# A change to a kernel

A Trainium2 kernel in raw Bass. Each change is traced through the code before it is run; then its result is given, and at the end why.

## The inputs

From the reference program:

~~~python
kernel_name = 'mk_adaln_d1_jaxref_r4_1663d6'
~~~

The reference program's inputs, by name, type and shape:

~~~text
L0_attn_hidden_states: float32 [2, 2048, 512]
L0_attn_in_proj_w: float32 [2048, 512]
L0_attn_conv_w: float32 [1024, 1, 4]
L0_attn_conv_b: float32 [1024]
L0_attn_x_proj_w: float32 [160, 1024]
L0_attn_dt_proj_w: float32 [1024, 128]
L0_attn_dt_proj_b: float32 [1024]
L0_attn_A_log: float32 [1024, 16]
L0_attn_D: float32 [1024]
L0_attn_out_proj_w: float32 [512, 1024]
L0_ffn_factors: float32 [8, 512, 512]
L0_ffn_bias: float32 [512]
L0_c: float32 [2, 512]
L0_wmod: float32 [512, 3072]
~~~

## The kernel

This version passes the check below. Parts that the changes do not touch are left out, as marked.

~~~python
from contextlib import ExitStack
import itertools
import math
import concourse.bass as bass
from concourse import mybir
F32 = mybir.dt.float32
ALU = mybir.AluOpType
ACT = mybir.ActivationFunctionType
P = 128
BATCH, SEQ, DIM = 2, 2048, 512
E, N, TAPS, RANK_DT = 1024, 16, 4, 128
RANK = 8
EPS = 1e-5
ROWS = 256
LB = ROWS // P
CHUNKS = BATCH * SEQ // ROWS
KD = DIM // P
KE = E // P
PAIRS = KE // 2
UNITS = N * PAIRS
STEPS = UNITS // 2
BANKS = 3
QUAD = 4
QUADS = UNITS // QUAD
UB_RING = 3
# ... lines 26 to 37 left out
U_PAIRS = 3
H_TILES, Z_TILES = 3, 3
DT_PAIRS = 5
EVERY_POOL = (2, 2, 2, 1) * PAIRS
FIRST_POOL = (2, 2, 1, 1, 2, 1, 1, 1, 1, 1, 1, 1, 1, 1, 1, 1)
FOLD_POOL = (2, 2, 1, 1, 1, 1, 2, 1, 2, 2, 2, 1, 2, 2, 1, 1)
PER = CHUNKS // BATCH
POOLED = FIRST_POOL + FOLD_POOL + EVERY_POOL * (CHUNKS - 2)
FINAL = CHUNKS - 1
CONV_B, DT_B, SKIP, A_AT = TAPS, TAPS + 1, TAPS + 2, TAPS + 3
CHAN = A_AT + N
SA, CA, SB, CB = range(4)
STAGED = [0, 1, 3, 4, 2, 5]
HALVES = 2
MODS = 6
# ... lines 53 to 58 stand in the diff
def parts(unit):
    return unit // N, unit % N
def quad_of(unit):
    return unit // QUAD, unit % QUAD
def closes_pair(quad):
    return quad % (N // QUAD) == N // QUAD - 1
def on_pool(quad):
    return range(POOLED[quad]) if closes_pair(quad) else range(QUAD - POOLED[quad], QUAD)
def on_dve(unit):
    quad, i = quad_of(unit)
    return i not in on_pool(quad)
def ends_pool(unit):
    quad, i = quad_of(unit)
# ... lines 72 to 78 left out
ALL_UNITS = range(UNITS * CHUNKS)
# ... lines 80 to 82 left out
def seam_count(c):
    return c - c // PER
def seamed_count(quad):
    c, g = quad // QUADS, quad % QUADS
    return QUADS * (seam_count(c) - 1) + g + 1
def products_after(unit):
    return DVE_COUNT[unit]
def carries_after(unit):
    return CARRIED_COUNT[unit]
def bank_table():
    banks = []
    for unit in ALL_UNITS:
        banks.append(unit if unit < BANKS else banks[FREED[unit - BANKS]])
    return banks
def slot_table():
    slots, slot = [], 0
    for k in POOLED:
        if slot + k > P_RING:
            slot = 0
        slots.append(slot)
        slot += k
    return slots
FIRST_SLOT = slot_table()
def slots_of(quad):
    return range(FIRST_SLOT[quad], FIRST_SLOT[quad] + POOLED[quad])
def turned_before(quad):
    before = quad - 1
    while before >= 0 and set(slots_of(quad)).isdisjoint(slots_of(before)):
        before -= 1
    return before + 1
def build(nc, x, win_m, xp_t, dt_t, wo_t, chan, cond_t, wmod, factors, bias, out):
    x_rows = x.rearrange("b (n t p) d -> b n p t d", t=LB, p=P)
    out_rows = out.rearrange("b (n t p) d -> b n p t d", t=LB, p=P)
# ... lines 116 to 123 left out
    with ExitStack() as ctx:
        def sb(name, shape):
            return ctx.enter_context(nc.sbuf_tensor(name, shape, F32))
        def bank(name):
            return ctx.enter_context(nc.psum_tensor(name, [P, 512], F32))
        def sem(name):
            return ctx.enter_context(nc.semaphore(name))
        win_h = [sb(f"win_h{i}", [P, KD, P]) for i in range(H_TILES)]
        win_z = [sb(f"win_z{i}", [P, KD, P]) for i in range(Z_TILES)]
        xp = sb("xp", [P, KE, RANK_DT + 2 * N])
        dtw = sb("dtw", [P, E])
        wo = sb("wo", [P, KE, DIM])
        ffn = sb("ffn", [P, KD, DIM])
        ident = sb("ident", [P, P])
        ch = sb("ch", [P, KE, CHAN])
        conv = sb("conv", [P, KE, TAPS + 1])
        tap_diag = sb("tap_diag", [P, len(PE_TAPS), KE, P])
        decay_rate = sb("decay_rate", [P, KE, N])
        mods = sb("mods", [P, 4, KD, BATCH])
# ... lines 143 to 149 stand in the diff
        pre_z = sb("pre_z", [P, 2 * 2 * (TAPS - 1 + ROWS)])
        pre = [pre_z[:, i * 2 * (TAPS - 1 + ROWS):(i + 1) * 2 * (TAPS - 1 + ROWS)].rearrange("p (j r) -> p j r", j=2)
               for i in range(2)]
        hist = [sb(f"hist{i}", [P, KE, TAPS - 1]) for i in range(BATCH)]
        tanh_s = sb("tanh_s", [P, 512])
        hc = sb("hc", [P, KE, ROWS])
        dtr = tanh_s[:, 0:ROWS]
        bc_s = tanh_s[0:2 * N, ROWS:2 * ROWS]
        stat_a = sb("stat_a", [P, LB, 6])
        mv_a = sb("mv_a", [P, LB, 2])
        nrm_a = sb("nrm_a", [P, 2, LB])
        dt = sb("dt", [P, DT_PAIRS, 2, ROWS])
        u = sb("u", [P, U_PAIRS, 2, ROWS])
        b_all = sb("b_all", [P, N, ROWS])
        c_all = sb("c_all", [P, N, ROWS])
        ub = sb("ub", [P, UB_RING, QUAD, 2, ROWS])
# ... lines 166 to 174 stand in the diff
        z2 = pre_z[:, 0:LB * DIM].rearrange("p (t d) -> p t d", t=LB)
        stat_c = sb("stat_c", [P, LB, 6])
        mv_c = sb("mv_c", [P, LB, 2])
        nrm_c = sb("nrm_c", [P, 2, LB])
        warm = sb("warm", [P, 1])
        mod_row = [hc[0:BATCH, 2 * j:2 * j + 2, :].rearrange("p k r -> p (k r)") for j in range(2)]
        spare = [hT[i][:, :, :].rearrange("p k r -> p (k r)").rearrange("p (t d) -> p t d", t=2) for i in range(H_RING)]
        mod_row += [spare[2][0:BATCH, j, :] for j in range(2)]
# ... lines 183 to 185 left out
        bias_gate = dt[0:BATCH, DT_PAIRS - 1, :, :].rearrange("p j r -> p (j r)")
        cond_all = xc[:, :, :].rearrange("p t d -> p (t d)").rearrange("p (k b q) -> p k b q", k=KD, b=BATCH)
        decay = [bank(f"decay{i}") for i in range(BANKS)]
        y_bank = bank("y_bank")
        bank_a = [bank(f"bank_a{i}") for i in range(2)]
        bank_c = [bank(f"bank_c{i}") for i in range(2)]
        ub_made, decay_made, scanned = sem("ub_made"), sem("decay_made"), sem("scanned")
# ... lines 193 to 199 stand in the diff
        c_full = [sem(f"c_full{i}") for i in range(2)]
        c_free = [sem(f"c_free{i}") for i in range(2)]
        xa_loaded, bn_a, stats_a, norm_a, z_a = sem("xa_loaded"), sem("bn_a"), sem("stats_a"), sem("norm_a"), sem("z_a")
        pre_made, tap_done, tapped, diag_made, tanh_h_made, skip_made = sem("pre_made"), sem("tap_done"), sem("tapped"), sem("diag_made"), sem("tanh_h_made"), sem("skip_made")
        pair_read = sem("pair_read")
        dt_made, u_made = sem("dt_made"), sem("u_made")
        h_loaded = [sem(f"h_loaded{i}") for i in range(H_TILES)]
        z_loaded = [sem(f"z_loaded{i}") for i in range(Z_TILES)]
        h_used, z_used = sem("h_used"), sem("z_used")
        bc_stored, h_copied = sem("bc_stored"), sem("h_copied")
        b_loaded = [sem(f"b_loaded{i}") for i in range(2)]
        c_loaded = [sem(f"c_loaded{i}") for i in range(2)]
        fac_added = sem("fac_added")
        ffn_loaded, bias_loaded, ffn_stored = sem("ffn_loaded"), sem("bias_loaded"), sem("ffn_stored")
        wo_scaled, ffn_scaled = sem("wo_scaled"), sem("ffn_scaled")
        wo_kept, wo_stored, ffn_kept, bias_gated = sem("wo_kept"), sem("wo_stored"), sem("ffn_kept"), sem("bias_gated")
        xc_loaded, bn_c, stats_c, norm_c, z_c = sem("xc_loaded"), sem("bn_c"), sem("stats_c"), sem("norm_c"), sem("z_c")
        tanh_g_made, out_stored = sem("tanh_g_made"), sem("out_stored")
        small_loaded, xp_loaded, wo_loaded = sem("small_loaded"), sem("xp_loaded"), sem("wo_loaded")
        stage_loaded = [sem(f"stage_loaded{i}") for i in range(2)]
        stage_used = [sem(f"stage_used{i}") for i in range(2)]
        consts_made, rate_exp, cond_tanh, prep = sem("consts_made"), sem("rate_exp"), sem("cond_tanh"), sem("prep")
        bias_scaled, mods_copied, mods_turned = sem("bias_scaled"), sem("mods_copied"), sem("mods_turned")
        b_spread, b_first, c_first = sem("b_spread"), sem("b_first"), sem("c_first")
        u_first, ub_first = sem("u_first"), sem("ub_first")
        sums_out, norm_l, shift_l, z_l, h2_made = sem("sums_out"), sem("norm_l"), sem("shift_l"), sem("z_l"), sem("h2_made")
        mods_made, rows_abs, rows_sign, rows_made, ident_set = sem("mods_made"), sem("rows_abs"), sem("rows_sign"), sem("rows_made"), sem("ident_set")
# ... lines 227 to 230 left out
        def rows_of(view, c):
            return view[c // PER, c % PER]
        def wait_u(eng, pairs):
            if pairs == 1:
                eng.wait_ge(u_first, 1)
            else:
                wait(eng, u_made, pairs - 1)
# ... lines 238 to 241 left out
        def _(sp):
# ... lines 243 to 246 left out
            def store_bc(c, par):
                sp.wait_ge(a_free[1], A_FREES * c + 4)
                sp.dma_start(bc_dram[par].rearrange("i (n r) -> (i n) r", n=N), bc_s[:, :]).then_inc(bc_stored, 16)
            def load_b(c, par, h):
                if c:
                    sp.wait_ge(ub_made, QUADS * c - 2 * (1 - h) - 1)
                    wait(sp, column_made, SEAM_COLUMNS * seam_count(c - 1))
# ... lines 254 to 256 left out
                sp.dma_start(b_all[:, n0:n0 + N // 2, :].rearrange("p n r -> p (n r)"), src).then_inc(b_loaded[h], 16)
            def load_c(c, par, h):
                if c:
                    sp.wait_ge(multiplied, products_after(UNITS * c - (1 if h else N // 2 + 1)))
                    sp.wait_ge(pooled, QUADS * c - 2 * (1 - h))
# ... lines 262 to 276 left out
            def load_z(c, m):
# ... lines 278 to 286 left out
                sp.dma_start(win_z[i % Z_TILES][:, :, :], win_m[KE + m]).then_inc(z_loaded[i % Z_TILES], 16)
# ... lines 288 to 305 left out
            def load_quad(dst, i, at, loaded):
                src = bc_dram[0, i:i + 1, at * QUAD * ROWS:(at + 1) * QUAD * ROWS].to_broadcast([P, QUAD * ROWS])
                sp.dma_start(dst[:, at * QUAD:(at + 1) * QUAD, :].rearrange("p n r -> p (n r)"), src).then_inc(loaded, 16)
# ... lines 309 to 328 left out
            def load_xc(c):
                if c == 0:
                    sp.wait_ge(ffn_scaled, HALVES)
                wait(sp, out_stored, 16 * c)
# ... lines 333 to 337 left out
            def one_round(c, par, la, lc):
# ... lines 339 to 353 left out
                if c == PER + 1:
                    sp.wait_ge(c_full[0], C_JOBS * PER)
                    sp.wait_ge(c_full[1], C_JOBS * PER)
# ... lines 357 to 359 left out
                if la is not None:
# ... lines 361 to 368 left out
                    if c == 0:
                        sp.wait_ge(rows_made, 2 * BATCH)
                        for b in range(BATCH):
# ... lines 372 to 374 left out
                    if c == PER:
                        sp.wait_ge(c_full[0], C_JOBS * (PER - 1) + 5)
                        sp.wait_ge(c_full[1], C_JOBS * (PER - 1) + 5)
# ... lines 378 to 380 left out
                    store_bc(c + 1, 1 - par)
                    load_b(c + 1, 1 - par, 0)
                if la is not None:
                    load_b(c + 1, 1 - par, 1)
                load_z(c, 3)
                if la is not None:
                    load_c(c + 1, 1 - par, 0)
                for m in (4, 5, 6):
                    load_z(c, m)
            def store_out(c):
                for t in range(LB):
# ... lines 392 to 397 left out
            for t in range(LB):
                sp.wait_ge(c_free[t], c_jobs + 2)
                sp.dma_start(rows_of(out_rows, FINAL)[:, t, :], xc[:, t, :]).then_inc(out_stored, 16)
            sp.wait_ge(out_stored, 16 * (CHUNKS + 1))
            sp.wait_ge(bc_stored, 16 * CHUNKS)
        @block.gpsimd
        def _(pool):
            pool.memset(ident[:, :], 1.0).then_inc(ident_set, 1)
# ... lines 406 to 416 stand in the diff
            def deviations(c, mv, nrm, done, normed, used):
                pool.wait_ge(done, c + 1)
                wait(pool, used, c)
                pool.tensor_tensor(nrm[:, 0, :], mv[:, :, 1], small[:, 1, :], ALU.add).then_inc(normed, 1)
                pool.wait_ge(normed, NORMS * c + 1)
                pool.tensor_tensor(nrm[:, 0, :], nrm[:, 0, :], small[:, 0, :], ALU.pow).then_inc(normed, 1)
            def norm_before(c):
                deviations(c, mv_a, nrm_a, stats_a, norm_a, z_a)
            def norm_after(c):
                deviations(c, mv_c, nrm_c, stats_c, norm_c, z_c)
            def make_u(c, q):
                pair, k = PAIRS * c + q, slice(2 * q, 2 * q + 2)
# ... lines 429 to 445 stand in the diff
                if n == 0 or quad == 1:
                    wait_u(pool, PAIRS * c + q + 1)
                if quad == N // QUAD:
                    pool.wait_ge(b_first, 16)
                if q == 0 and n % (N // 2) == 0 or quad == 1:
                    pool.wait_ge(b_loaded[2 * n // N], 16 * c + 16)
                wait(pool, scanned, QUAD * (quad - UB_RING + 1))
                pool.tensor_tensor(ub[:, slot, :, :, :],
                                   u[:, (PAIRS * c + q) % U_PAIRS, :, :].unsqueeze(1).to_broadcast([P, QUAD, 2, ROWS]),
                                   b_all[:, n:n + QUAD, :].unsqueeze(2).to_broadcast([P, QUAD, 2, ROWS]),
                                   ALU.mult).then_inc(ub_made, 1)
            def multiply_c(quad):
                c, g = quad // QUADS, quad % QUADS
                n = QUAD * g % N
                if quad == 0:
                    pool.wait_ge(c_first, 16)
                elif g < N // QUAD:
                    pool.wait_ge(c_loaded[2 * n // N], 16 * c + 16)
                last = QUAD * quad + on_pool(quad)[-1]
                pool.wait_ge(scanned, last + 1)
                pool.wait_ge(carried, carries_after(last))
                k, slot, n = POOLED[quad], FIRST_SLOT[quad], n + on_pool(quad)[0]
                part = state_p[:, slot:slot + k, :, :]
                pool.tensor_tensor(part, part, c_all[:, n:n + k, :].unsqueeze(2).to_broadcast([P, k, 2, ROWS]),
                                   ALU.mult).then_inc(pooled, 1)
            def add_factor(r):
                pool.wait_ge(ffn_loaded, 16)
                wait(pool, fac_added, 16 * (r - 1))
                pool.dma_start(ffn[:, :, :], fac_v[r], accum_op=ALU.add).then_inc(fac_added, 16)
            def keep_wo(i):
                if i == 0:
                    pool.wait_ge(wo_loaded, 16)
                    pool.wait_ge(rows_made, BATCH)
                wait(pool, wo_stored, 16 * i)
                pool.tensor_tensor(spare[2], wo[:, 2 * i:2 * i + 2, :], ga[:, 1:2, :].to_broadcast([P, 2, DIM]),
                                   ALU.mult).then_inc(wo_kept, 1)
            def scale_wo(i):
                pool.wait_ge(wo_kept, i + 1)
                part = wo[:, 2 * i:2 * i + 2, :]
                pool.tensor_tensor(part, part, ga[:, 0:1, :].to_broadcast([P, 2, DIM]), ALU.mult).then_inc(wo_scaled, 1)
            def keep_ffn(i):
                if i == 0:
                    pool.wait_ge(fac_added, 16 * (RANK - 1))
                    pool.wait_ge(rows_made, 2 * BATCH)
                    pool.wait_ge(c_full[1], 2)
                wait(pool, ffn_stored, 16 * i)
                pool.tensor_tensor(spare[0], ffn[:, 2 * i:2 * i + 2, :], gb[:, 1:2, :].to_broadcast([P, 2, DIM]),
                                   ALU.mult).then_inc(ffn_kept, 1)
            def scale_ffn(i):
                pool.wait_ge(ffn_kept, i + 1)
                part = ffn[:, 2 * i:2 * i + 2, :]
                pool.tensor_tensor(part, part, gb[:, 0:1, :].to_broadcast([P, 2, DIM]), ALU.mult).then_inc(ffn_scaled, 1)
            def make_diagonals():
                pool.wait_ge(prep, 3)
                pool.wait_ge(consts_made, 1)
                for i, k in enumerate(PE_TAPS):
                    pool.tensor_tensor(tap_diag[:, i, :, :], ident[:, :].unsqueeze(1).to_broadcast([P, KE, P]),
                                       conv[:, :, k:k + 1].to_broadcast([P, KE, P]), ALU.mult).then_inc(diag_made, 1)
# ... lines 504 to 507 left out
            def one_round(c, par, la, lc):
                for g in range(QUADS):
                    quad = QUADS * c + g
# ... lines 511 to 514 left out
                    if lc is not None and g == 9:
                        norm_after(c - 1)
                    if quad + UB_RING - 1 < QUADS * CHUNKS:
                        make_ub(quad + UB_RING - 1)
                    if la is not None and (c + 1) % PER and g == 14:
                        add_column(c + 1, slice(0, 1), 1, slice(0, N // 2))
                    if c % PER and g == 0:
                        add_column(c, slice(0, 1), 2, slice(N // 2, N))
                    if c % PER and g == 2:
                        add_column(c, slice(1, 2), 3)
                    if c % PER and g == 6:
                        add_column(c, slice(2, 4), 5)
# ... lines 527 to 541 left out
                    if la is not None and g == 12:
                        make_u(c + 1, 0)
                    if la is not None and (c + 1) % PER and g == 13:
                        carry_seam(c + 1, 0)
                    if c % PER and g == 4:
                        carry_seam(c, 1)
            rounds(one_round)
            for t in range(LB):
                pool.wait_ge(stats_c, FINAL + 1 + t)
                if t == 0:
                    pool.wait_ge(z_c, FINAL)
                pool.tensor_tensor(nrm_c[:, 0, t:t + 1], mv_c[:, t, 1:2], small[:, 1, 0:1], ALU.add).then_inc(norm_l, 1)
                pool.wait_ge(norm_l, 2 * t + 1)
                pool.tensor_tensor(nrm_c[:, 0, t:t + 1], nrm_c[:, 0, t:t + 1], small[:, 0, 0:1], ALU.pow).then_inc(norm_l, 1)
        @block.scalar
        def _(act):
# ... lines 558 to 591 stand in the diff
                    last = act.activation(dst[:, t, :], src[:, t, :], ACT.Identity,
                                          bias=nrm[:, 1, t:t + 1], scale=nrm[:, 0, t:t + 1])
                last.then_inc(done, 1)
            def modulate(src, dst, j, b, shift, scale):
                for i in range(2):
                    k = 2 * j + i
                    last = act.activation(dst[:, k, :], src[:, i * ROWS:(i + 1) * ROWS], ACT.Identity,
                                          bias=mods[:, shift, k, b:b + 1], scale=mods[:, scale, k, b:b + 1])
# ... lines 600 to 602 left out
            def modulate_before(c, j):
# ... lines 604 to 607 left out
                modulate(bank_a[j], hT[c % H_RING], j, c // PER, SA, CA).then_inc(a_free[j], 1)
            def copy_h(c, q):
                i, bk = q % 2, h_lane(c, q)
                h = bk[:, :].rearrange("p (j r) -> p j r", j=2)
                pair = slice(2 * q, 2 * q + 2)
# ... lines 613 to 616 left out
                wait(act, tapped, PAIRS * c + q - 1)
                step = 3 * (PAIRS * c + q)
                act.activation(pre[i][:, :, 0:TAPS - 1], hist[c // PER][:, pair, :], ACT.Copy).then_inc(h_copied, 1)
                act.activation(pre[i][:, :, TAPS - 1:], h, ACT.Copy).then_inc(h_copied, 1)
                act.wait_ge(h_copied, step + 1)
                act.activation(hist[c // PER][:, pair, :], h[:, :, ROWS - TAPS + 1:], ACT.Copy).then_inc(h_copied, 1)
                act.wait_ge(h_copied, step + 3)
                for j in range(2):
                    e = 2 * q + j
                    last = act.activation(h[:, j, :], h[:, j, :], ACT.Identity,
                                          bias=conv[:, e, TAPS:TAPS + 1], scale=conv[:, e, TAPS - 1:TAPS])
# ... lines 628 to 635 left out
            def skip(c, q):
                pair = PAIRS * c + q
                act.wait_ge(a_free[q % 2], A_FREES * c + 2 + q // 2)
                wait(act, skip_turned, pair - 1)
                for j in range(2):
                    e = 2 * q + j
                    last = act.activation(skipped[:, q % 2, j, :], hc[:, e, :], ACT.Identity, scale=ch[:, e, SKIP:SKIP + 1])
                last.then_inc(skip_made, 1)
            def copy_y(pair):
                c, q = pair // PAIRS, pair % PAIRS
                act.wait_ge(turned_p, N // QUAD * (pair + 1))
                act.wait_ge(turned_d, products_after(N * (pair + 1) - 1))
                if pair == 0:
# ... lines 649 to 653 left out
                act.activation(y_rows[:, :, 2 * q * P:2 * (q + 1) * P], y_bank[:, :].rearrange("p (t e) -> p t e", t=LB),
                               ACT.Copy).then_inc(y_copied, 1)
            def copy_dt(c):
                act.wait_ge(a_full[0], A_JOBS[0] * c + 4)
                act.activation(dtr[:, :], bank_a[0][:, 0:ROWS], ACT.Copy).then_inc(a_free[0], 1)
            def copy_bc(c):
                act.wait_ge(a_full[1], A_JOBS[1] * c + 4)
                wait(act, bc_stored, 16 * c)
                act.activation(bc_s[:, :], bank_a[1][0:2 * N, 0:ROWS], ACT.Copy).then_inc(a_free[1], 1)
            def soft_dt(c, q):
                pair = PAIRS * c + q
                act.wait_ge(a_full[q % 2], A_JOBS[q % 2] * c + 5 + q // 2)
                if pair == DT_PAIRS - 1:
                    act.wait_ge(bias_scaled, 1)
                wait_u(act, pair - DT_PAIRS + 1)
                wait(act, decay_made, N * (pair - DT_PAIRS + 1))
                for j in range(2):
                    e, src = 2 * q + j, bank_a[q % 2][:, j * ROWS:(j + 1) * ROWS]
                    last = act.activation(dt[:, pair % DT_PAIRS, j, :], src, ACT.Softplus, bias=ch[:, e, DT_B:DT_B + 1])
                last.then_inc(dt_made, 1)
            def add_seam(quad):
                c, g = quad // QUADS, quad % QUADS
# ... lines 676 to 696 stand in the diff
                if q == 0:
                    act.wait_ge(bc_stored, 16 * (c + 2))
                    act.wait_ge(a_full[0], A_JOBS[0] * (c + 2))
                    act.wait_ge(a_full[1], A_JOBS[1] * (c + 2))
                if q:
                    act.wait_ge(c_free[(q - 1) % 2], C_JOBS * c + (q - 1) // 2 + 1)
                act.activation(tanh_s[:, :], bank_c[q % 2][:, :], ACT.Tanh, scale=0.5).then_inc(tanh_g_made, 1)
            def tanh_gate_last(q):
# ... lines 705 to 711 left out
                act.activation(tanh_s[:, :], bank_a[q % 2][:, :], ACT.Tanh, scale=0.5).then_inc(tanh_g_made, 1)
# ... lines 713 to 716 left out
            def modulate_after(c, j):
# ... lines 718 to 722 left out
                modulate(bank_c[j], hT[c % H_RING], j, c // PER, SB, CB).then_inc(c_free[j], 1)
            def rows_absolute(i, factor):
                for b in range(BATCH):
                    act.wait_ge(rows_sign, BATCH * i + b + 1)
                    act.activation(bank_c[b][:, :], bank_c[b][:, :], ACT.Abs, scale=2.0 * factor).then_inc(rows_abs, 1)
            act.wait_ge(small_loaded, 32)
            act.activation(decay_rate[:, :, :], ch[:, :, A_AT:], ACT.Exp).then_inc(rate_exp, 1)
            act.activation(cond_s[:, :, :], cond[:, :, :], ACT.Tanh, scale=0.5).then_inc(cond_tanh, 1)
# ... lines 731 to 738 left out
                tanh_before(0, q - 1)
            tanh_before(0, PAIRS - 1)
            act.activation(warm[:, :], ident[:, 0:1], ACT.Softplus)
            copy_bc(0)
            copy_dt(0)
# ... lines 744 to 749 stand in the diff
                    step = STEPS * c + s
                    pair = 2 * step // N
                    if c % PER and s % 2 == 0:
                        add_seam(step // 2)
                    decays(2 * step)
                    if 2 * s % N == 4 and pair:
                        copy_y(pair - 1)
                    if la is not None:
# ... lines 758 to 764 left out
                    if lc is not None and s == 23:
                        modulate_after(c - 1, 1)
                    if c == 0 and s == 1:
                        skip(0, 0)
                    if c == 0 and s == 2:
# ... lines 770 to 775 stand in the diff
                        make_column(c, 0, slice(N // 2, N))
                    if c % PER and s == 5:
                        make_column(c, 1)
                    if c % PER and s == 12:
                        make_column(c, 2)
                        make_column(c, 3)
                    if lc is not None and s in (1, 3, 5):
# ... lines 783 to 785 left out
                    if la is not None:
# ... lines 787 to 791 left out
                            tanh_before(c + 1, SILU_AT[c > 0][a])
                        if a in TAP_AT[c > 0]:
                            copy_h(c + 1, TAP_AT[c > 0][a])
                        if s == 22:
                            copy_bc(c + 1)
# ... lines 797 to 803 stand in the diff
                        z_before(c + 2)
                    if lc is not None:
                        if s == 21:
                            z_after(c - 1)
                        if s == 22:
                            act.wait_ge(mods_made, 4)
                            modulate_after(c - 1, 0)
                    if la is not None and s == 31:
                        tanh_gate(c, 0)
                    if la is None and s in (20, 21, 23, 25):
                        tanh_gate_last({20: 0, 21: 1, 23: 2, 25: 3}[s])
            rounds(one_round)
            for i in range(UNITS * CHUNKS - BANKS, UNITS * CHUNKS):
                keep_carry(freed_as[i])
            copy_y(PAIRS * CHUNKS - 1)
            for t in range(LB):
                act.wait_ge(shift_l, t + 1)
                act.activation(z2[:, t, :], xc[:, t, :], ACT.Identity,
                               bias=nrm_c[:, 1, t:t + 1], scale=nrm_c[:, 0, t:t + 1]).then_inc(z_l, 1)
            for t in range(LB):
                act.wait_ge(a_full[t], a_jobs + 5)
                for k in range(KD):
                    made = act.activation(hT[(FINAL + 1) % H_RING][:, k, t * P:(t + 1) * P], bank_a[t][:, k * P:(k + 1) * P], ACT.Identity,
                                          bias=mods[:, SB, k, BATCH - 1:BATCH],
                                          scale=mods[:, CB, k, BATCH - 1:BATCH])
                made.then_inc(h2_made, 1)
        @block.tensor
        def _(pe):
            def turn_skip(pair):
                pe.wait_ge(skip_made, pair + 1)
                wait(pe, y_copied, pair)
                for j in range(2):
                    for t in range(LB):
                        at = (2 * t + j) * P
                        last = pe.matmul(y_bank[:, at:at + P], skipped[:, pair % 2, j, t * P:(t + 1) * P], ident[:, :],
                                         start=(j == 0 and t == 0), stop=False, is_transpose=True, skip_group_check=True)
                last.then_inc(skip_turned, 1)
            def turn_state(tile, last_of_pair):
                for j in range(2):
                    for t in range(LB):
                        at = (2 * t + j) * P
                        last = pe.matmul(y_bank[:, at:at + P], tile[:, j, t * P:(t + 1) * P], ident[:, :],
                                         start=False, stop=last_of_pair, is_transpose=True, skip_group_check=True)
                return last
            def turn_on_dve(unit):
                if on_dve(unit):
                    i = products_after(unit)
                    pe.wait_ge(multiplied, i)
                    turn_state(sc_d[:, (i - 1) % D_RING, :, :], unit % N == N - 1).then_inc(turned_d, 1)
            def turn_on_pool(quad):
                pe.wait_ge(pooled, quad + 1)
                k, slot = POOLED[quad], FIRST_SLOT[quad]
# ... lines 856 to 875 left out
            def turn_x(c, j):
                pe.wait_ge(z_a, c + 1)
                wait(pe, a_free[j], A_FREES * c)
                wait(pe, dt_made, PAIRS * c)
# ... lines 880 to 933 left out
            def expand_dt(c, q):
                pe.wait_ge(a_free[q % 2], A_FREES * c + 4)
                if q >= 2:
                    pe.wait_ge(dt_made, PAIRS * c + q - 1)
# ... lines 938 to 942 left out
            def project_gate(c, q, j):
                if j == 0:
                    wait(pe, c_free[q % 2], C_JOBS * c + q // 2)
# ... lines 946 to 998 left out
            def project_gate_last(q, j):
                if j == 0 and q < 2:
                    pe.wait_ge(a_free[q], a_frees)
                    pe.wait_ge(dt_made, PAIRS * CHUNKS)
# ... lines 1003 to 1054 left out
            def mod_rows(j, b):
                pe.wait_ge(stage_loaded[j % 2], 16 * (j // 2 + 1))
                if j == 4:
                    pe.wait_ge(prep, 4)
# ... lines 1059 to 1066 left out
            pe.wait_ge(prep, 2)
# ... lines 1068 to 1096 left out
            def one_round(c, par, la, lc):
                for s in range(STEPS):
# ... lines 1099 to 1112 left out
                    if c == 0:
# ... lines 1114 to 1119 left out
                        if s == 26:
                            pe.wait_ge(rows_made, 2 * BATCH)
# ... lines 1122 to 1164 left out
                    if la is not None:
# ... lines 1166 to 1182 left out
            turn_on_pool(QUADS * CHUNKS - 1)
            turn_on_dve(UNITS * CHUNKS - 1)
# ... lines 1185 to 1189 left out
            for t in range(LB):
                pe.wait_ge(c_free[t], c_jobs + 1)
                pick = ident[0:BATCH, BATCH - 1:BATCH].to_broadcast([BATCH, P])
                pe.matmul(bank_c[t][:, :], pick, bias_row[:, :], start=True, stop=False)
                turn_z_last(t)
            for t in range(LB):
                pe.wait_ge(h2_made, t + 1)
                for k in range(KD):
                    made = pe.matmul(bank_c[t][:, :], hT[(FINAL + 1) % H_RING][:, k, t * P:(t + 1) * P], ffn[:, k, :],
                                     start=False, stop=(k == KD - 1))
                made.then_inc(c_full[t], 1)
        @block.vector
# ... lines 1202 to 1209 stand in the diff
                    dve.wait_ge(ub_first, unit + 1)
                elif i == 0 and quad // QUADS % PER:
                    dve.wait_ge(ub_seamed, seamed_count(quad))
                elif i == 0:
                    dve.wait_ge(ub_made, quad)
                if on_dve(unit):
                    dst = bk[:, :]
                else:
                    if i == on_pool(quad)[0]:
                        wait(dve, turned_p, turned_before(quad))
# ... lines 1220 to 1226 stand in the diff
                n, i, bk = unit % N, products_after(unit) - 1, decay[bank_of[unit]]
                if unit < QUAD:
                    dve.wait_ge(c_first, 16)
                elif unit % UNITS < N:
                    dve.wait_ge(c_loaded[2 * n // N], 16 * (unit // UNITS) + 16)
                wait(dve, turned_d, i - D_RING + 1)
                dve.wait_ge(scanned, unit + 1)
                dve.tensor_tensor(sc_d[:, i % D_RING, :, :], bk[:, :].rearrange("p (j r) -> p j r", j=2),
                                  c_all[:, n:n + 1, :].to_broadcast([P, 2, ROWS]), ALU.mult).then_inc(multiplied, 1)
            def stats(c, src, stat, bn, used):
                wait(dve, used, c)
                for t in range(LB):
                    last = dve.bn_stats(stat[:, t, :], src[:, t, :])
                last.then_inc(bn, 1)
            def means(c, stat, mv, bn, done, normed):
                dve.wait_ge(bn, c + 1)
                wait(dve, normed, NORMS * c)
                for t in range(LB):
                    last = dve.bn_aggr(mv[:, t, :], stat[:, t, :])
                last.then_inc(done, 1)
            def shifts(c, mv, nrm, normed):
                dve.wait_ge(normed, NORMS * c + 2)
                for t in range(LB):
                    dve.tensor_scalar(nrm[:, 1, t:t + 1], mv[:, t, 0:1], nrm[:, 0, t:t + 1], -1.0,
                                      ALU.mult, ALU.mult).then_inc(normed, 1)
# ... lines 1252 to 1254 left out
            def taps(c, q):
                bk = h_lane(c, q)
                dve.wait_ge(pre_made, PAIRS * c + q + 1)
                for k in range(DVE_TAPS):
                    for j in range(2):
                        e, part = 2 * q + j, bk[:, j * ROWS:(j + 1) * ROWS]
                        if k:
                            dve.wait_ge(tap_done, TAP_STEPS * (PAIRS * c + q) + 2 * (k - 1) + j + 1)
                        dve.scalar_tensor_tensor(out=part, in0=pre[q % 2][:, j, k:k + ROWS], scalar=conv[:, e, k:k + 1],
                                                 in1=part, op0=ALU.mult, op1=ALU.add).then_inc(tap_done, 1)
            def silu_before(c, q):
                dve.wait_ge(tanh_h_made, PAIRS * c + q + 1)
                wait(dve, skip_made, PAIRS * (c - 1) + q + 1)
                wait_u(dve, PAIRS * (c - 1) + q + 1)
                dve.scalar_tensor_tensor(out=hc[:, 2 * q:2 * q + 2, :].rearrange("p k r -> p (k r)"), in0=tanh_s[:, :],
                                         scalar=1.0, in1=h_lane(c, q)[:, :], op0=ALU.add,
                                         op1=ALU.mult).then_inc(a_free[q % 2], 1)
            def silu_gate(c, q):
# ... lines 1273 to 1275 left out
                dve.scalar_tensor_tensor(out=yg[:, 2 * q:2 * q + 2, :].rearrange("p k r -> p (k r)"), in0=tanh_s[:, :],
                                         scalar=1.0, in1=bank_c[q % 2][:, :], op0=ALU.add,
                                         op1=ALU.mult).then_inc(c_free[q % 2], 1)
            def silu_gate_last(q):
# ... lines 1280 to 1282 left out
                dve.scalar_tensor_tensor(out=yg[:, 2 * q:2 * q + 2, :].rearrange("p k r -> p (k r)"), in0=tanh_s[:, :],
                                         scalar=1.0, in1=bank_a[q % 2][:, :], op0=ALU.add,
                                         op1=ALU.mult).then_inc(a_free[q % 2], 1)
            def gate_sums_last(q):
                dve.wait_ge(a_full[q % 2], a_jobs + 3 + q // 2)
                part = yg[:, 2 * q:2 * q + 2, :].rearrange("p k r -> p (k r)")
                dve.tensor_tensor(part, bank_a[q % 2][:, :], part, ALU.mult).then_inc(a_free[q % 2], 1)
            def gate_sums(c, q):
                dve.wait_ge(c_full[q % 2], C_JOBS * c + 3 + q // 2)
                part = yg[:, 2 * q:2 * q + 2, :].rearrange("p k r -> p (k r)")
                dve.tensor_tensor(part, bank_c[q % 2][:, :], part, ALU.mult).then_inc(c_free[q % 2], 1)
            def residual_mixer(c, t):
# ... lines 1295 to 1297 left out
                dve.tensor_tensor(xc[:, t, :], bank_c[t][:, :], xc[:, t, :], ALU.add).then_inc(c_free[t], 1)
# ... lines 1299 to 1302 left out
            def add_ffn(c, t):
                dve.wait_ge(c_full[t], C_JOBS * c + 7)
                dve.tensor_tensor(xc[:, t, :], bank_c[t][:, :], xc[:, t, :], ALU.add).then_inc(c_free[t], 1)
            def scale_bias():
                dve.wait_ge(bias_loaded, 16 * BATCH)
                dve.wait_ge(bias_gated, 16 * BATCH)
                dve.scalar_tensor_tensor(out=bias_row[:, :], in0=bias_row[:, :], scalar=math.sqrt(RANK), in1=bias_gate,
                                         op0=ALU.mult, op1=ALU.mult).then_inc(bias_scaled, 1)
            def copy_mods(i, kind):
                dve.wait_ge(mods_turned, i + 1)
                dst = mods[:, kind, :, :].rearrange("p k b -> p (k b)")
                one = 1.0 if kind in (CA, CB) else 0.0
                dve.tensor_scalar(dst, bank_c[i % 2][:, 0:KD * BATCH], one, None, ALU.add).then_inc(mods_made, 1)
            def copy_mod_rows(i):
                dve.wait_ge(stage_used[i % 2], i // 2 + 1)
                dve.tensor_copy(mod_row[i], bank_c[i % 2][0:BATCH, :]).then_inc(mods_copied, 1)
            def sign_rows(i, gates):
                for b in range(BATCH):
                    dve.wait_ge(stage_used[i], 3)
                    dve.tensor_scalar(gates[:, b, :], bank_c[b][:, :], 0.0, -0.5, ALU.is_ge, ALU.add).then_inc(rows_sign, 1)
            def clamp_rows(i, gates, factor):
                for b in range(BATCH):
                    dve.wait_ge(rows_abs, BATCH * i + b + 1)
                    dve.scalar_tensor_tensor(out=gates[:, b, :], in0=bank_c[b][:, :], scalar=0.5 * factor, in1=gates[:, b, :],
                                             op0=ALU.max, op1=ALU.mult).then_inc(rows_made, 1)
            def make_first_u():
                dve.wait_ge(dt_made, 1)
                dve.tensor_tensor(u[:, 0, :, :], dt[:, 0, :, :], hc[:, 0:2, :], ALU.mult).then_inc(u_first, 1)
            def make_first_ub(n):
# ... lines 1332 to 1334 left out
                dve.tensor_tensor(ub[:, 0, n, :, :], u[:, 0, :, :], b_row.unsqueeze(1).to_broadcast([P, 2, ROWS]),
                                  ALU.mult).then_inc(ub_first, 1)
            dve.wait_ge(cond_tanh, 1)
            dve.scalar_tensor_tensor(out=cond_s[:, :, :], in0=cond_s[:, :, :], scalar=1.0, in1=cond[:, :, :],
                                     op0=ALU.add, op1=ALU.mult).then_inc(prep, 1)
            dve.wait_ge(prep, 1)
            dve.tensor_scalar(cond_h[:, :, :], cond_s[:, :, :], 0.5, None, ALU.mult).then_inc(prep, 1)
            dve.tensor_scalar(conv[:, :, :], ch[:, :, 0:TAPS + 1], 0.5, None, ALU.mult).then_inc(prep, 1)
            stats_before(0)
            means(0, stat_a, mv_a, bn_a, stats_a, norm_a)
            shifts(0, mv_a, nrm_a, norm_a)
            copy_mod_rows(0)
            copy_mod_rows(1)
            copy_mods(0, SA)
            copy_mods(1, CA)
# ... lines 1350 to 1359 stand in the diff
                silu_before(0, q - 1)
            silu_before(0, PAIRS - 1)
            stats_before(1)
# ... lines 1363 to 1369 stand in the diff
                    a = s - H_LATE if c == 0 else s
                    scan(unit)
                    if c + 2 < CHUNKS and s == 25:
                        stats_before(c + 2)
                    if lc is not None and s == 29:
# ... lines 1375 to 1383 left out
                    if lc is not None and s == 18:
                        means(c - 1, stat_c, mv_c, bn_c, stats_c, norm_c)
                    if lc is not None and s == 20:
# ... lines 1387 to 1403 left out
                    if lc is not None:
# ... lines 1405 to 1416 left out
                    if la is not None:
# ... lines 1418 to 1430 left out
            for t in range(LB):
# ... lines 1432 to 1434 left out
                dve.tensor_tensor(xc[:, t, :], bank_c[t][:, :], xc[:, t, :], ALU.add).then_inc(c_free[t], 1)
# ... lines 1436 to 1443 left out
            for t in range(LB):
                dve.wait_ge(norm_l, 2 * t + 2)
                dve.tensor_scalar(nrm_c[:, 1, t:t + 1], mv_c[:, t, 0:1], nrm_c[:, 0, t:t + 1], -1.0,
                                  ALU.mult, ALU.mult).then_inc(shift_l, 1)
            for t in range(LB):
                dve.wait_ge(c_full[t], c_jobs + 2)
                dve.tensor_tensor(xc[:, t, :], bank_c[t][:, :], xc[:, t, :], ALU.add).then_inc(c_free[t], 1)
# ... lines 1451 to 1471 left out
~~~

## The check

Each version is built for the chip and then run in the instruction-level simulator with its race detector on. The run must end, and the outputs must be finite and agree with the reference within bounds. A version can fail by a data race, a semaphore race, a deadlock, NaN or inf, wrong values, a read of memory that it has not written, or a refusal by the build. The simulator fills memory that was never written with NaN and refuses most reads of bytes that still belong to an earlier tile.

## Change 1, to the kernel above

~~~diff
--- before.py
+++ after.py
@@ -53,6 +53,8 @@
 A_JOBS, A_FREES, C_JOBS = (6, 6), 4, 7
 NORMS = 2 + LB
 SEAM_COLUMNS, SEAM_ADDS = PAIRS + 1, PAIRS
+FAR, SLOWEST = 1e30, 1e-27
+MARK_AT = {30: 0, 4: 1, 12: 2, 20: 3}
 def wait(eng, sem, value):
     if value > 0:
         eng.wait_ge(sem, value)
@@ -143,7 +145,7 @@
         cond = sb("cond", [P, KD, BATCH])
         cond_s = sb("cond_s", [P, KD, BATCH])
         cond_h = sb("cond_h", [P, KD, BATCH])
-        small = sb("small", [P, 2, LB])
+        small = sb("small", [P, 3, LB])
         bias_row = sb("bias_row", [BATCH, DIM])
         xa = sb("xa", [P, LB, DIM])
         hT = [sb(f"hT{i}", [P, KD, ROWS]) for i in range(H_RING)]
@@ -166,9 +168,9 @@
         state_p = sb("state_p", [P, P_RING, 2, ROWS])
         sc_d = sb("sc_d", [P, D_RING, 2, ROWS])
         skipped = sb("skipped", [P, 2, 2, ROWS])
-        carry = [sb(f"carry{i}", [P, N, KE]) for i in range(BATCH)]
-        seam = [sb(f"seam{i}", [P, N, PAIRS]) for i in range(2)]
-        column = sb("column", [P, N, PAIRS])
+        carry = sb("carry", [P, N, KE])
+        seam = sb("seam", [P, N, KE])
+        column = sb("column", [P, N, KE])
         y_rows = sb("y_rows", [P, LB, E])
         xc = sb("xc", [P, LB, DIM])
         yg = sb("yg", [P, KE, ROWS])
@@ -193,7 +195,7 @@
         turned_d, turned_p = sem("turned_d"), sem("turned_p")
         multiplied, pooled, carried = sem("multiplied"), sem("pooled"), sem("carried")
         skip_turned, y_copied = sem("skip_turned"), sem("y_copied")
-        ub_seamed, seam_decay, seam_made, seam_zeroed = sem("ub_seamed"), sem("seam_decay"), sem("seam_made"), sem("seam_zeroed")
+        ub_seamed, seam_decay, seam_made, marked = sem("ub_seamed"), sem("seam_decay"), sem("seam_made"), sem("marked")
         seam_added, column_made = sem("seam_added"), sem("column_made")
         a_full = [sem(f"a_full{i}") for i in range(2)]
         a_free = [sem(f"a_free{i}") for i in range(2)]
@@ -406,11 +408,10 @@
             pool.wait_ge(ident_set, 1)
             pool.affine_select(out=ident[:, :], in_=ident[:, :], compare_op=ALU.is_equal, fill=0.0, base=0,
                                pattern=[[-1, P]], channel_multiplier=1).then_inc(consts_made, 1)
-            for i, value in enumerate((-0.5, EPS)):
+            for i, value in enumerate((-0.5, EPS, FAR)):
                 last = pool.memset(small[:, i, :], value)
             last.then_inc(ident_set, 1)
             for b in range(BATCH):
-                pool.memset(carry[b][:, :, :], 0.0)
                 last = pool.memset(hist[b][:, :, :], 0.0)
             last.then_inc(consts_made, 1)
             pool.wait_ge(ident_set, 2)
@@ -429,17 +430,17 @@
                 pool.wait_ge(dt_made, pair + 1)
                 pool.tensor_tensor(u[:, pair % U_PAIRS, :, :], dt[:, pair % DT_PAIRS, :, :], hc[:, k, :], ALU.mult).then_inc(u_made, 1)
             def carry_seam(c, half):
-                qs = slice(2 * half, 2 * half + 2)
+                es = slice(KE // 2 * half, KE // 2 * (half + 1))
                 pool.wait_ge(seam_decay, 2 * seam_count(c) - 1 + half)
-                pool.wait_ge(carried, carries_after(UNITS * (c - 1) + N * qs.stop - 1))
-                odd = carry[c // PER][:, :, :].rearrange("p n (q j) -> p n q j", j=2)[:, :, qs, 1]
-                part = seam[c % 2][:, :, qs]
-                pool.tensor_tensor(part, part, odd, ALU.mult).then_inc(seam_made, 1)
+                pool.wait_ge(carried, carries_after(UNITS * (c - 1) + N * es.stop // 2 - 1))
+                part = carry[:, :, es]
+                pool.tensor_tensor(part, part, seam[:, :, es], ALU.mult).then_inc(seam_made, 1)
             def add_column(c, qs, columns, ns=slice(0, N)):
                 pool.wait_ge(column_made, SEAM_COLUMNS * (seam_count(c) - 1) + columns)
                 pool.wait_ge(seam_made, 2 * seam_count(c) - 1 + qs.start // 2)
-                part = seam[c % 2][:, ns, qs]
-                pool.tensor_tensor(part, part, column[:, ns, qs], ALU.add).then_inc(seam_added, 1)
+                es = slice(2 * qs.start, 2 * qs.stop)
+                part = carry[:, ns, es]
+                pool.tensor_tensor(part, part, column[:, ns, es], ALU.add).then_inc(seam_added, 1)
             def make_ub(quad):
                 c, g = quad // QUADS, quad % QUADS
                 q, n, slot = QUAD * g // N, QUAD * g % N, quad % UB_RING
@@ -558,34 +559,36 @@
             def keep_carry(unit):
                 quad, i = quad_of(unit)
                 pair, n = parts(unit)
-                q, kept, k = pair % PAIRS, carry[pair // PAIRS // PER], POOLED[quad]
+                q, k = pair % PAIRS, POOLED[quad]
+                act.wait_ge(scanned, unit + 1)
                 if on_dve(unit):
-                    act.wait_ge(multiplied, products_after(unit))
                     src = decay[bank_of[unit]][:, :].rearrange("p (j r) -> p j r", j=2)[:, :, ROWS - 1]
-                    dst = kept[:, n, 2 * q:2 * q + 2]
+                    dst = carry[:, n, 2 * q:2 * q + 2]
                 else:
-                    act.wait_ge(scanned, unit + 1)
                     if not ends_pool(unit):
                         return
                     src = state_p[:, FIRST_SLOT[quad]:FIRST_SLOT[quad] + k, :, ROWS - 1]
-                    dst = kept[:, n + 1 - k:n + 1, 2 * q:2 * q + 2]
+                    dst = carry[:, n + 1 - k:n + 1, 2 * q:2 * q + 2]
                 act.activation(dst, src, ACT.Copy).then_inc(carried, 1)
             def decays(unit):
                 pair, n = parts(unit)
                 bk = decay[bank_of[unit]]
                 if n == 0:
-                    act.wait_ge(dt_made, pair + 1)
+                    act.wait_ge(marked, pair + 1)
                 if unit >= BANKS:
                     before = freed_as[unit - BANKS]
                     keep_carry(before)
                     if on_dve(before):
-                        act.activation(bk[:, ROWS:ROWS + 1], ident[:, 0:1], ACT.Copy, scale=0.0)
+                        act.wait_ge(multiplied, products_after(before))
                         act.wait_ge(carried, carries_after(before))
                 for j in range(2):
                     e = 2 * (pair % PAIRS) + j
-                    last = act.activation(bk[:, j * ROWS + j:(j + 1) * ROWS],
-                                          dt[:, pair % DT_PAIRS, j, j:], ACT.Exp, scale=decay_rate[:, e, n:n + 1])
+                    last = act.activation(bk[:, j * ROWS:(j + 1) * ROWS],
+                                          dt[:, pair % DT_PAIRS, j, :], ACT.Exp, scale=decay_rate[:, e, n:n + 1])
                 last.then_inc(decay_made, 1)
+            def mark_starts(pair):
+                wait_u(act, pair + 1)
+                act.activation(dt[:, pair % DT_PAIRS, :, 0], small[:, 2, :], ACT.Copy).then_inc(marked, 1)
             def normalize(c, nrm, src, dst, chain, done):
                 act.wait_ge(chain, NORMS * c + NORMS)
                 for t in range(LB):
@@ -676,21 +679,23 @@
                 q, n = QUAD * g // N, QUAD * g % N
                 act.wait_ge(ub_made, quad)
                 act.wait_ge(seam_added, SEAM_ADDS * (seam_count(c) - 1) + (min(q, 2) + 1 if q or n >= N // 2 else 0) + 1)
-                act.activation(ub[:, quad % UB_RING, :, 1, 0], seam[c % 2][:, n:n + QUAD, q], ACT.Copy).then_inc(ub_seamed, 1)
+                act.activation(ub[:, quad % UB_RING, :, :, 0], carry[:, n:n + QUAD, 2 * q:2 * q + 2], ACT.Copy).then_inc(ub_seamed, 1)
             def make_column(c, q, ns=slice(0, N)):
                 pair = PAIRS * c + q
                 act.wait_ge(u_made, pair)
                 if q == 0:
                     act.wait_ge(b_loaded[2 * ns.start // N], 16 * c + 16)
                 wait(act, seam_added, SEAM_ADDS * (seam_count(c) - 1))
-                act.activation(column[:, ns, q], b_all[:, ns, 0], ACT.Identity,
-                               scale=u[:, pair % U_PAIRS, 1, 0:1]).then_inc(column_made, 1)
-            def seam_decays(c, par, half):
+                for j in range(2):
+                    last = act.activation(column[:, ns, 2 * q + j], b_all[:, ns, 0], ACT.Identity,
+                                          scale=u[:, pair % U_PAIRS, j, 0:1])
+                last.then_inc(column_made, 1)
+            def seam_decays(c, half):
                 act.wait_ge(dt_made, PAIRS * c + 2 * half + 2)
-                wait(act, ub_seamed, QUADS * seam_count(c - 2))
-                for q in (2 * half, 2 * half + 1):
-                    e, slot = 2 * q + 1, (PAIRS * c + q) % DT_PAIRS
-                    last = act.activation(seam[par][:, :, q], decay_rate[:, e, :], ACT.Exp, scale=dt[:, slot, 1, 0:1])
+                wait(act, seam_made, 2 * seam_count(c - 1) - 1 + half if seam_count(c - 1) else 0)
+                for e in range(KE // 2 * half, KE // 2 * (half + 1)):
+                    slot = (PAIRS * c + e // 2) % DT_PAIRS
+                    last = act.activation(seam[:, :, e], decay_rate[:, e, :], ACT.Exp, scale=dt[:, slot, e % 2, 0:1])
                 last.then_inc(seam_decay, 1)
             def tanh_gate(c, q):
                 act.wait_ge(c_full[q % 2], C_JOBS * c + q // 2 + 1)
@@ -744,6 +749,7 @@
             soft_dt(0, 0)
             soft_dt(0, 1)
             act.wait_ge(prep, 5)
+            mark_starts(0)
             def one_round(c, par, la, lc):
                 for s in range(STEPS):
                     a = s - H_LATE if c == 0 else s
@@ -770,6 +776,8 @@
                         soft_dt(0, 2)
                         soft_dt(0, 3)
                     decays(2 * step + 1)
+                    if s in MARK_AT and (s != 30 or la is not None):
+                        mark_starts(PAIRS * (c + s // 30) + MARK_AT[s])
                     if c == 0 and s in (7, 12):
                         rows_absolute(s // 12, (0.5, RANK ** -0.5)[s // 12])
                     if c % PER and s == 1:
@@ -797,7 +805,7 @@
                         if s == 19:
                             skip(c + 1, 0)
                         if s in (27, 31) and (c + 1) % PER:
-                            seam_decays(c + 1, 1 - par, s // 31)
+                            seam_decays(c + 1, s // 31)
                         if s == 28 and (c + 1) % PER:
                             make_column(c + 1, 0, slice(0, N // 2))
                     if c + 2 < CHUNKS and s == 30:
@@ -1202,8 +1210,6 @@
         def _(dve):
             def scan(unit):
                 quad, i = quad_of(unit)
-                pair, n = parts(unit)
-                q, carried_in = pair % PAIRS, carry[pair // PAIRS // PER]
                 bk = decay[bank_of[unit]]
                 dve.wait_ge(decay_made, unit + 1)
                 if unit < QUAD:
@@ -1220,7 +1226,7 @@
                     dst = state_p[:, FIRST_SLOT[quad] + i - on_pool(quad)[0], :, :].rearrange("p j r -> p (j r)")
                 dve.tensor_tensor_scan(dst, bk[:, :],
                                        ub[:, quad % UB_RING, i, :, :].rearrange("p j r -> p (j r)"),
-                                       carried_in[:, n, 2 * q:2 * q + 1], ALU.mult, ALU.add).then_inc(scanned, 1)
+                                       0.0, ALU.mult, ALU.add).then_inc(scanned, 1)
             def multiply_c(unit):
                 if not on_dve(unit):
                     return
@@ -1350,10 +1356,7 @@
             dve.wait_ge(prep, 2)
             dve.tensor_copy(cond_all, cond_h[:, :, :].unsqueeze(3).to_broadcast([P, KD, BATCH, P])).then_inc(prep, 1)
             dve.wait_ge(rate_exp, 1)
-            dve.tensor_scalar(decay_rate[:, :, :], decay_rate[:, :, :], -1.0, None, ALU.mult).then_inc(prep, 1)
-            for i in range(BANKS):
-                last = dve.memset(decay[i][:, ROWS:ROWS + 1], 0.0)
-            last.then_inc(seam_zeroed, 1)
+            dve.tensor_scalar(decay_rate[:, :, :], decay_rate[:, :, :], -1.0, -SLOWEST, ALU.mult, ALU.min).then_inc(prep, 1)
             taps(0, 0)
             for q in range(1, PAIRS):
                 taps(0, q)
@@ -1363,7 +1366,6 @@
             make_first_u()
             for n in range(QUAD):
                 make_first_ub(n)
-            dve.wait_ge(seam_zeroed, 1)
             def one_round(c, par, la, lc):
                 for s in range(STEPS):
                     unit = UNITS * c + 2 * s
~~~

### Trace

1. The diff, in order.
   - Constants `FAR`, `SLOWEST`, `MARK_AT`.
   - `small` gains a third row.
   - `carry` becomes one [P,16,8] tile; `seam` and `column` become [P,16,8].
   - Semaphore `seam_zeroed` gives way to `marked`.
   - A third memset of `small`; the `carry` memsets go.
   - `carry_seam` and `add_column` work in place in `carry`.
   - `keep_carry` waits on `scanned` for every unit; the `multiplied` wait moves into `decays`.
   - `decays` writes all 512 columns and waits on `marked`.
   - `mark_starts` writes `dt[..., 0]`.
   - `add_seam`, `make_column`, `seam_decays` cover both halves j.
   - The rate is clamped, the bank memsets go, and the scan starts from 0.0.

2. Space. `carry` drops from 1024 to 512 bytes a partition, `seam` stays at 512, `column` rises from 256 to 512, `small` by 8. The total falls.

3. Is `small[:, 2, :]` written before ACT reads it? Pool writes the rows, increments `ident_set`, and waits for 2 before the norms. Norms lead to DVE's `shifts`, and DVE later issues `make_first_u`, whose `u_first` `mark_starts(0)` waits for. The write is ordered ahead of the read.

4. Does the mark cut the scan? The rate is at most -1e-27 and dt is 1e30, so the exponent is at most -1000 and Exp gives 0; a rate of -16 gives -1.6e31, finite in fp32. The scan restarts at column 0 and at column 256. All 512 PSUM columns are written, so removing the memset of column `ROWS` exposes nothing.

5. Does marking destroy a dt value still needed? `wait_u(act, pair + 1)` puts the write after u was formed. `seam_decays(c+1, 0)` at s=27 reads pairs 0 and 1; their marks come at s=30 and s=4. Half 1 at s=31 reads pairs 2 and 3, marked at s=12 and s=20 later. The s=27 reads and s=30 write share ACT. Between them `decays` waits for scans that needed decays issued after s=27, and ACT is strict FIFO by the Trainium skill (VectorE and ScalarE pages). The old value is used first.

6. Can the marks hang? Pair 0 of chunk c+1 is marked at s=30; Pool makes its u at g=12, after `make_ub` of g=14, which needs 48 scans, and ACT has then issued 62 decays. Pair 1 at s=4 needs its u before `make_ub(4)` at g=2, whose predecessor asks for 4 scans while 10 decays are out. Pairs 2 and 3 at s=12 and s=20 are no earlier than `make_column` at s=12 demands of both. The exact `make_u` lines for q>0 are left out; no printed line closes a cycle. Each mark precedes its decays (s=8, 16, 24, and 0).

7. Is the in-place carry safe? `carry_seam(c,0)` has `es.stop` 4, so it waits for unit 31 of the previous chunk; half 1, `es.stop` 8, for unit 63. `add_column` waits on `seam_made`. `add_seam` waits on `seam_added`, with counts 1, 2, 3, 4, 4 for q=0 low, q=0 high, 1, 2, 3, matching four adds. `keep_carry` of the new chunk follows `scanned`, which follows `ub_seamed`, so the copied cell is free. Chunk 8 has no seam and simply overwrites. No cell is lost.

8. Is the single `seam` tile overwritten early? For chunk 2 half 0 the wait is `seam_made` 2·1-1 = 1, chunk 1's half 0; half 1 waits 2. For chunk 9, `seam_count(8)` is 7, so 13 and 14, chunk 7's. Pool has read before ACT writes. `column` still waits for all adds at q=0.

9. Now the moved wait. Before, a DVE unit's copy was behind `act.wait_ge(multiplied, products_after(unit))`. Now `act.wait_ge(scanned, unit + 1)` alone precedes `src = decay[bank_of[unit]]...` and the copy. Only afterwards comes `act.wait_ge(multiplied, products_after(before))`. DVE's `multiply_c(unit)` also waits `scanned >= unit + 1` and reads `bk[:, :]`, the same bank on all four quadrants. Does another line order the two?

10. Take unit 0: quad 0 has `POOLED` 2 and does not close a pair, so units 2 and 3 are Pool's and units 0 and 1 are DVE's. When scan(0) increments `scanned` to 1, ACT at `decays(3)` (or whichever unit frees it) may run `keep_carry(0)`, and DVE may run `multiply_c(0)`. The multiply does not wait for `carried`; the copy does not wait for `multiplied`. For a middle unit 20 the waits are `scanned >= 21` on both sides, again nothing else. The last loop of `keep_carry(freed_as[i])` has the same single wait. Where DVE issues the multiply among its scans is left out, but no DVE position makes `scanned` from that same unit imply the multiply that must follow it.

11. Does a pair of reads matter? The values agree, since neither writes. Yet the Trainium skill (PSUM page) says ScalarE and VectorE on one bank and quadrant at once raise `PSUM_COLLISION`, reads against reads included, and readers get wrong data. The old wait kept them apart. The Exp write to the bank is still behind both `multiplied` and `carried`, so that access is ordered; for Pool units `scanned` suffices because the product reads `state_p`.

12. Remaining operands: `column` takes a [P,1] scale per half, `ub[..., 0]` receives [P,4,2], and the scan's 0.0 immediate replaces a pointer. The shapes match.

13. Weighing. The arithmetic, marking order and carry ring close. One thing stays open: ACT's copy from a decay bank and DVE's product from that bank have no order, on nearly every DVE unit. The forecast is a PSUM bank conflict reported as a race; the doubt is whether the detector counts two reads.

Verdict before the run: it fails with a data race (chance of passing: 42 in 100).

### Result

The version failed with a data race.

~~~text
PsumBankConflict: PSUM bank conflict (core 0): Activation READ(decay0) and the earlier DVE READ(decay0) both use PSUM bank 0, partitions 0-31, and nothing orders them: the earlier instruction is DVE instruction #39 and engine Activation is only synchronized with DVE instructions through #35.
Prior Instruction I-21064 : DVE TensorTensor wait:S[scanned]>=1 out=[dt.float32@sc_d_set:[[1536, 128], [1, 512]]] in=[dt.float32@decay0_set:[[512, 128], [1, 512]], dt.float32@c_all_set:[[4096, 128], [0, 2], [1, 256]]] op=AluOpType.mult  update:S[multiplied]++1
Current Instruction I-3132 : ACT Activation wait:S[scanned]>=1 out=[dt.float32@carry_set:[[128, 128], [1, 2]]] in=[dt.float32@decay0_set+255:[[512, 128], [256, 2]], 0, 1, 0] func=ActivationFunctionType.Copy  update:S[carried]++1
~~~

## Trying a fix

Steps 9 to 11 found it: the Activation read of `decay0+255` is `keep_carry(0)`, the DVE read is `multiply_c(0)`; both wait only for `scanned` at 1, so ACT knows DVE through #35 while the product is #39. The `multiplied` wait belongs ahead of the copy.

~~~diff
--- before.py
+++ after.py
@@ -563,4 +563,5 @@
                 act.wait_ge(scanned, unit + 1)
                 if on_dve(unit):
+                    act.wait_ge(multiplied, products_after(unit))
                     src = decay[bank_of[unit]][:, :].rearrange("p (j r) -> p j r", j=2)[:, :, ROWS - 1]
                     dst = carry[:, n, 2 * q:2 * q + 2]
@@ -580,5 +581,4 @@
                     keep_carry(before)
                     if on_dve(before):
-                        act.wait_ge(multiplied, products_after(before))
                         act.wait_ge(carried, carries_after(before))
                 for j in range(2):
~~~

Each copy from a decay bank now follows that unit's product, including in the final loop. The Exp write stays ordered, since `decays` calls `keep_carry` first and still waits for `carried`. ACT already had to wait for the same product before that Exp, and the version before the change had this wait ahead of the copy and passed, so a new cycle is unlikely. The remaining risk is a hidden second fault: the in-place `carry`, or the mark at s=30 after the seam reads. The printed counts support both, so passing is likelier. Chance of passing: 77 in 100.

The patched version passed the check.

The run confirms that the `multiplied` wait ahead of the copy cures the fault; the patched version was not run on a chip. The kept `scanned` wait adds nothing for DVE units, and only the copy's overlap with the product is given up. The sentence "both wait only for `scanned`" in the try is false: `multiply_c(0)` also waits for `c_first`. That `products_after(unit)` counts the unit's own product rests on left-out lines that fill `DVE_COUNT`; the printed `turn_on_dve` uses it that way. In the final loop no Exp follows, so there the wait is new beside the failing version.

## Why change 1 failed

The rule is the one that the Trainium skill's PSUM page gives in step 11: two engines may not use one bank and quadrant unordered, even for two reads. Before the change, the wait on `multiplied` in `keep_carry` protected the copy. By that page, overlapping reads on a chip raise `PSUM_COLLISION` and mostly return wrong data, so a run on a chip can give wrong results (not run).

The trace in hindsight. The forecast was right, and for the real cause; steps 9 to 11 decided it, and steps 9 and 11 hold. Step 10's "again nothing else" is too strong: `multiply_c` also has a wait on `turned_d`, and for the first quad on `c_first`. Neither is a wait for the copy, so its finding stands. The strict FIFO that step 5 uses stands on the TensorE and PSUM pages. The result settles the doubt in step 13: two reads by different engines do count. Step 6 rested partly on left-out `make_u` lines, and its `make_column` argument covers only chunks with a seam. Step 10 left the position of the multiply among DVE's scans open, rightly, since the finding did not need it. The trace named no second fault. Its closings on marking, the carry and the single `seam` tile agree with the patched version, which keeps those lines and passes.

To carry over. When a wait is moved past a PSUM read because the values do not need it, check whether it also kept two engines' accesses to one bank and quadrant apart; a shared producer semaphore does not order two consumers.
